# Layer-norm moments of the block epilogue moved from ScalarE accumulations to VectorE reductions, with the squaring on GpSimd and a rescheduled variance step

A Trainium2 kernel in raw Bass, reviewed for correctness before it was run.

## The reference

~~~python
import numpy as np
import jax
import jax.numpy as jnp
def _softmax(x, axis=-1):
    return jax.nn.softmax(x, axis=axis)
def _gelu(x):
    return jax.nn.gelu(x, approximate=True)
def _silu(x):
    return jax.nn.silu(x)
def _sigmoid(x):
    return jax.nn.sigmoid(x)
def _layernorm(x, axis=-1, eps=1e-05):
    m = jnp.mean(x, axis=axis, keepdims=True)
    v = jnp.var(x, axis=axis, keepdims=True)
    return (x - m) / jnp.sqrt(v + eps)
def _scatter_add(tgt, idx, src, axis=0):
    return tgt.at[idx].add(src)
def _segment_sum(src, seg, n):
    return jax.ops.segment_sum(src, seg, n)
kernel_name = 'mk_adj_resnorm_d4_adj_r2_af7c5c'
def setup_inputs(seed: int=0):
    np.random.seed(seed)
    _w = jnp.asarray
    def _rec_inputs():
        import jax
        import jax.numpy as jnp
        _gk = jax.random.key(seed)
        x = -0.006082 + 1.001 * jax.random.normal(jax.random.fold_in(_gk, 1), (4096, 64), jnp.float32)
        _w = (1.0 + jnp.arange(4096, dtype=jnp.float32)) ** (-0.5)
        _w = _w / _w.mean()
        _pij = jnp.clip(0.000976562 * _w[:, None] * _w[None, :], 0.0, 1.0)
        _a = jax.random.uniform(jax.random.fold_in(_gk, 2), (4096, 4096)) < _pij
        adj = _a.astype(jnp.int32)
        return (x, adj)
    x, adj = _rec_inputs()
    def _L0_gnn_setup():
        import jax, jax.numpy as jnp
        import numpy as np
        ALPHA = 0.2
        NEG_INF = -9000000000000000.0
        key = jax.random.key(seed)
        k1, k2, k3, k4 = jax.random.split(key, 4)
        N, F_IN, F_OUT = (512, 64, 64)
        h = jax.random.normal(k1, (N, F_IN), dtype=jnp.float32)
        adj = jax.random.randint(k2, (N, N), 0, 2, dtype=jnp.int32)
        lim_W = 1.414 * np.sqrt(6.0 / (F_IN + F_OUT))
        W = jax.random.uniform(k3, (F_IN, F_OUT), minval=-lim_W, maxval=lim_W, dtype=jnp.float32)
        lim_a = 1.414 * np.sqrt(6.0 / (2 * F_OUT + 1))
        a = jax.random.uniform(k4, (2 * F_OUT, 1), minval=-lim_a, maxval=lim_a, dtype=jnp.float32)
        return {'h': h, 'adj': adj, 'W': W, 'a': a}
    _L0_gnn_all = _L0_gnn_setup()
    _L0_gnn_in = {k: v for k, v in _L0_gnn_all.items() if k in ('W', 'a')}
    del _L0_gnn_all
    def _L1_gnn_setup():
        import jax, jax.numpy as jnp
        import numpy as np
        N = 4096
        F_IN = 64
        F_OUT = 64
        NEG_SLOPE = 0.01
        MASK_FILL = -1000000000000.0
        key = jax.random.key(seed)
        k1, k2, k3, k4 = jax.random.split(key, 4)
        x = jax.random.normal(k1, (N, F_IN), dtype=jnp.float32)
        adj_matrix = jax.random.randint(k2, (N, N), 0, 2, dtype=jnp.int32)
        W = jax.random.normal(k3, (F_IN, F_OUT), dtype=jnp.float32) * (1.0 / np.sqrt(F_IN))
        a = jax.random.normal(k4, (2 * F_IN, 1), dtype=jnp.float32) * (1.0 / np.sqrt(2 * F_IN))
        return {'x': x, 'adj_matrix': adj_matrix, 'W': W, 'a': a}
    _L1_gnn_all = _L1_gnn_setup()
    _L1_gnn_in = {k: v for k, v in _L1_gnn_all.items() if k in ('W', 'a')}
    del _L1_gnn_all
    def _L2_gnn_setup():
        import jax, jax.numpy as jnp
        import numpy as np
        N = 4096
        D = 64
        NEG_INF = -9000000000000000.0
        LEAKY_SLOPE = 0.01
        key = jax.random.key(seed)
        k1, k2, k3 = jax.random.split(key, 3)
        h = jax.random.normal(k1, (N, D), dtype=jnp.float32)
        adj = jax.random.randint(k2, (N, N), 0, 2, dtype=jnp.int32)
        bound = float(np.sqrt(6.0 / (2 * D + 1)))
        a = jax.random.uniform(k3, (2 * D, 1), dtype=jnp.float32, minval=-bound, maxval=bound)
        return {'h': h, 'adj': adj, 'a': a}
    _L2_gnn_all = _L2_gnn_setup()
    _L2_gnn_in = {k: v for k, v in _L2_gnn_all.items() if k in ('a',)}
    del _L2_gnn_all
    def _L3_gnn_setup():
        import jax, jax.numpy as jnp
        import numpy as np
        ALPHA = 0.2
        NEG_BIG = jnp.float32(-9000000000000000.0)
        key = jax.random.key(seed)
        k1, k2, k3, k4 = jax.random.split(key, 4)
        N, F_IN, F_OUT = (4096, 64, 64)
        inputs = jax.random.normal(k1, (N, F_IN), dtype=jnp.float32)
        adj = jax.random.randint(k2, (N, N), 0, 2, dtype=jnp.int32)
        gain = 1.414
        lim_w = gain * np.sqrt(6.0 / (F_IN + F_OUT))
        W = jax.random.uniform(k3, (F_IN, F_OUT), dtype=jnp.float32, minval=-lim_w, maxval=lim_w)
        lim_a = gain * np.sqrt(6.0 / (2 * F_OUT + 1))
        a = jax.random.uniform(k4, (2 * F_OUT, 1), dtype=jnp.float32, minval=-lim_a, maxval=lim_a)
        return {'inputs': inputs, 'adj': adj, 'W': W, 'a': a}
    _L3_gnn_all = _L3_gnn_setup()
    _L3_gnn_in = {k: v for k, v in _L3_gnn_all.items() if k in ('W', 'a')}
    del _L3_gnn_all
    return {'x': x, 'adj': adj, 'L0_gnn_W': _L0_gnn_in['W'], 'L0_gnn_a': _L0_gnn_in['a'], 'L1_gnn_W': _L1_gnn_in['W'], 'L1_gnn_a': _L1_gnn_in['a'], 'L2_gnn_a': _L2_gnn_in['a'], 'L3_gnn_W': _L3_gnn_in['W'], 'L3_gnn_a': _L3_gnn_in['a']}
def reference(x, adj, L0_gnn_W, L0_gnn_a, L1_gnn_W, L1_gnn_a, L2_gnn_a, L3_gnn_W, L3_gnn_a):
    import jax
    import jax.numpy as jnp
    def _L0_gnn_ref(h, adj, W, a):
        import jax, jax.numpy as jnp
        import numpy as np
        ALPHA = 0.2
        NEG_INF = -9000000000000000.0
        F_OUT = W.shape[1]
        Wh = h @ W
        a1, a2 = (a[:F_OUT, 0], a[F_OUT:, 0])
        e = (Wh @ a1)[:, None] + (Wh @ a2)[None, :]
        e = jax.nn.leaky_relu(e, negative_slope=ALPHA)
        scores = jnp.where(adj > 0, e, jnp.float32(NEG_INF))
        attention = jax.nn.softmax(scores, axis=1)
        h_prime = attention @ Wh
        return jax.nn.elu(h_prime)
    def _L1_gnn_ref(x, adj_matrix, W, a):
        import jax, jax.numpy as jnp
        import numpy as np
        N = 4096
        F_IN = 64
        F_OUT = 64
        NEG_SLOPE = 0.01
        MASK_FILL = -1000000000000.0
        h = x @ W
        a1 = a[:F_OUT, 0]
        a2 = a[F_OUT:, 0]
        f1 = h @ a1
        f2 = h @ a2
        e = jax.nn.leaky_relu(f1[:, None] + f2[None, :], NEG_SLOPE)
        e = jnp.where(adj_matrix > 0, e, MASK_FILL)
        attention = jax.nn.softmax(e, axis=1)
        h_prime = attention @ h
        return jax.nn.elu(h_prime)
    def _L2_gnn_ref(h, adj, a):
        import jax, jax.numpy as jnp
        import numpy as np
        N = 4096
        D = 64
        NEG_INF = -9000000000000000.0
        LEAKY_SLOPE = 0.01
        a1 = a[:D, 0]
        a2 = a[D:, 0]
        src = h @ a1
        dst = h @ a2
        e = src[:, None] + dst[None, :]
        e = jnp.where(e > 0, e, LEAKY_SLOPE * e)
        e = jnp.where(adj > 0, e, NEG_INF)
        attention = jax.nn.softmax(e, axis=1)
        h_prime = attention @ h
        return h_prime
    def _L3_gnn_ref(inputs, adj, W, a):
        import jax, jax.numpy as jnp
        import numpy as np
        ALPHA = 0.2
        NEG_BIG = jnp.float32(-9000000000000000.0)
        Wh = inputs @ W
        F_out = W.shape[1]
        a_src = a[:F_out, 0]
        a_dst = a[F_out:, 0]
        e = (Wh @ a_src)[:, None] + (Wh @ a_dst)[None, :]
        e = jnp.where(e > 0, e, ALPHA * e)
        scores = jnp.where(adj > 0, e, NEG_BIG)
        attention = jax.nn.softmax(scores, axis=1)
        h_prime = attention @ Wh
        return jax.nn.elu(h_prime)
    x = _layernorm(x + _L0_gnn_ref(x, adj, L0_gnn_W, L0_gnn_a), axis=-1)
    x = _layernorm(x + _L1_gnn_ref(x, adj, L1_gnn_W, L1_gnn_a), axis=-1)
    x = _layernorm(x + _L2_gnn_ref(x, adj, L2_gnn_a), axis=-1)
    x = _layernorm(x + _L3_gnn_ref(x, adj, L3_gnn_W, L3_gnn_a), axis=-1)
    return x
_drawn_inputs = setup_inputs
def setup_inputs(seed=0):
    import zlib
    import numpy as np
    out = dict(_drawn_inputs(seed))
    spreads = {}
    factors = {}
    for name, (base, spread) in spreads.items():
        noise = np.random.default_rng([zlib.crc32(name.encode()), seed]).standard_normal(out[name].shape)
        drawn = base * np.exp(spread * noise) if base else spread * noise
        out[name] = jnp.asarray(drawn.astype(out[name].dtype))
    for name, factor in factors.items():
        out[name] = (out[name] * factor).astype(out[name].dtype)
    return out
~~~

## The kernel before

This version passed the check below.

Parts that the change does not touch are left out, as marked.

~~~python
from contextlib import ExitStack
import concourse.bass as bass
from concourse import mybir
from concourse.alu_op_type import AluOpType as ALU
ACT = mybir.ActivationFunctionType
AX_X = mybir.AxisListType.X
F32 = mybir.dt.float32
F16 = mybir.dt.float16
FP8 = mybir.dt.float8e4
U8 = mybir.dt.uint8
U32 = mybir.dt.uint32
I32 = mybir.dt.int32
RMAX = bass.bass_isa.ReduceOp.max
P = 128
N = 4096
D = 64
L = 4
NB = N // P
G = 8
GB = NB // G
GN = N // G
SLOPES = (0.2, 0.01, 0.01, 0.2)
HAS_ELU = (1.0, 1.0, 0.0, 1.0)
EPS = 1e-5
EDGE = 2.0
EDGE_BYTE = 64.0
EDGE_WORD = 0x40404040
S_COL, D_COL, H_COL = 0, 1, 2
PW = H_COL + D
EPI = 11
CT = 2
NC = NB // CT
ERING = 2
TRING = 4
SRING = 3
AHEAD = 12
VT = 4
NV = NB // VT
EARLY = 24
XPARTS = 4
BANKS = 7
F = D + 1
UP = 128.0
LOW = 4096.0
MAX_RANGE = 18.0
MAX_ABOVE = 2.0
MAX_SQUARE = 4761.0
K = 2.0 ** 40
ACT_TILES_FIRST = (2, 2, 1, 2)
ACT_TILES = (1, 1, 1, 2)
SETUP_AT = (1, 2, 3, 4, 6, 8, 9, 10, 11)
COPY_AT = (7, 9, 13)
EVACUATE_AT = 3
HSUM_AT, HCOPY_AT = 1, 3
RECIP_AT, EXP_AT, ELU_AT, MOMENTS_AT = 8, 11, 11, 14
MOMENTS_SOON = 12
EXP_LATE, ELU_LATE = 11, 11
DMAX_AT, V_AT = 8, 11
SPLIT_AT, LOWS_AT = (12, 13, 14, 15), (14, 15)
SHIFT_AT, LOW6_AT = 8, 12
LATE_AT = 13
class Bag:
    pass
def place(nc, ctx):
    m = Bag()
    def sb(name, shape, dt):
        return ctx.enter_context(nc.sbuf_tensor(name, shape, dt))
    m.mask = sb("mask", [P, G, NB, GN], FP8)
    m.x = sb("x", [P, NB, D], F32)
    m.stage = sb("stage", [P, SRING, CT, GN], I32)
    m.proj = sb("proj", [P, NB, PW + 1], F32)
    m.shared = sb("shared", [P, 2 * VT * F], F32)
    m.xT = m.shared[0:D, 0:GN]
    m.t2 = m.shared[:, 0:GB * D].rearrange("p (b n) -> p b n", b=GB)
    m.squared = m.t2
    m.vals = sb("vals", [P, NB * 4 * F], F16)
    m.srow = sb("srow", [P, G, GN], F32)
    m.steps = sb("steps", [P, TRING, CT, GN], FP8)
    m.edges = sb("edges", [P, ERING, 2, CT, GN], FP8)
    m.nd = sb("nd", [P, GB, F], F32)
    m.sums = sb("sums", [P, 4, GB, F], F32)
    low = m.sums[:, 2:4, :, :].rearrange("p a b n -> p (a b n)")
    m.t0 = low[:, 0:GB * F].rearrange("p (b n) -> p b n", b=GB)
    m.t1 = low[:, GB * F:GB * (F + D)].rearrange("p (b n) -> p b n", b=GB)
    m.small = sb("small", [P, 8, GB], F32)
    m.halfneg = sb("halfneg", [P, GB], F32)
    m.ident = sb("ident", [P, P], F32)
# ... lines 88 to 96 left out
    m.ps = ctx.enter_context(nc.psum_tensor("ps", [P, 8, 512], F32))
# ... lines 98 to 101 left out
def general(nc, m, x, out):
    with ExitStack() as ctx:
        def sem(name):
            return ctx.enter_context(nc.semaphore("g_" + name))
# ... lines 106 to 205 left out
        def _(act):
            bad = act.value_load(m.bad[0:1, 0:1], min_val=0, max_val=1)
            with act.If(bad > 0):
                with act.Fori(0, L) as l:
# ... lines 210 to 225 left out
                    with act.Fori(0, G) as g:
# ... lines 227 to 229 left out
                        nc.scalar.copy(rows, m.ps[:, 4:6, :]).then_inc(rows_ready, 1)
                        act.wait_ge(rows_ready, k + 1)
                        apart(act, k)
                        with act.Fori(0, NB // 2) as pair:
                            t = 2 * pair
                            for u in range(2):
                                n = k * NB + t + u
                                nc.scalar.activation(score[:, u, :], rows[:, 1, :], ACT.Identity,
                                                     bias=dslope[:, bass.ds(t + u, 1)]).then_inc(low_ready, 1)
                            for u in range(2):
                                n = k * NB + t + u
                                act.wait_ge(score_ready, n + 1)
                                apart(act, n)
                                nc.scalar.activation(prob[:, u, :], score[:, u, :], ACT.Exp).then_inc(exp_ready, 1)
                            act.wait_ge(exp_ready, k * NB + t + 2)
                            apart(act, k)
                            act.wait_ge(prob_used, k * NB + t + 2)
                            apart(act, k)
                        act.wait_ge(epi.x_ready, k + 1)
                        apart(act, k)
                        nc.scalar.copy(m.nd[:], m.ps[:, 6, 0:GB * (D + 1)].rearrange("p (b n) -> p b n", b=GB)
                                       ).then_inc(epi.nd_ready, 1)
                        epilogue_exp(nc, act, m, epi, k)
                        epilogue_moments(nc, act, m, epi, k)
        @block.vector
        def _(dve):
            bad = dve.value_load(m.bad[0:1, 0:1], min_val=0, max_val=1)
            with dve.If(bad > 0):
                with dve.Fori(0, L) as l:
                    nc.vector.tensor_copy(m.wcur[:], m.wall[:, bass.ds(l, 1), :].rearrange("p a n -> p (a n)"))
                    nc.vector.tensor_copy(m.pcur[:], m.par[:, bass.ds(l, 1), :].rearrange("p a n -> p (a n)")
                                          ).then_inc(par_ready, 1)
                    dve.wait_ge(par_ready, l + 1)
                    apart(dve, l)
                    dve.wait_ge(proj_ready, l * G + G)
                    apart(dve, l)
                    nc.vector.tensor_scalar(dneg, dcol, -1.0, None, ALU.mult).then_inc(dve_step, 1)
                    nc.vector.tensor_scalar(dslope, dcol, slope, None, ALU.mult)
                    dve.wait_ge(dve_step, l * 3 + 1)
                    apart(dve, l)
                    nc.vector.tensor_reduce(dnegmax, dneg, op=ALU.max, axis=AX_X).then_inc(dve_step, 1)
                    dve.wait_ge(dmin_ready, l + 1)
                    apart(dve, l)
                    nc.vector.tensor_scalar(dshift, dcol, dmin_neg, 1.0, ALU.add, ALU.add).then_inc(dve_step, 1)
                    dve.wait_ge(dve_step, l * 3 + 3)
                    apart(dve, l)
                    with dve.Fori(0, G) as g:
# ... lines 277 to 280 left out
                        with dve.Fori(0, NB) as t:
                            nc.vector.scalar_tensor_tensor(
                                acc, mask8[:, bass.ds(g, 1), bass.ds(t, 1), :].rearrange("p a b n -> p (a b n)"),
                                dshift[:, bass.ds(t, 1)], acc, ALU.mult, ALU.max).then_inc(acc_step, 1)
                            dve.wait_ge(acc_step, k * NB + t + 1)
                            apart(dve, k)
                        dve.wait_ge(accT_in_psum, k + 1)
                        apart(dve, k)
                        nc.vector.tensor_reduce(mu, m.ps[:, 3, :].rearrange("p (b n) -> p b n", b=GB),
                                                op=ALU.max, axis=AX_X).then_inc(chain, 1)
                        dve.wait_ge(chain, k * 7 + 2)
                        apart(dve, k)
                        nc.vector.tensor_scalar(q2, mu, 1.0 / EDGE_BYTE, dmin_neg, ALU.mult, ALU.subtract
                                                ).then_inc(chain, 1)
                        dve.wait_ge(chain, k * 7 + 3)
                        apart(dve, k)
                        nc.vector.scalar_tensor_tensor(q, q2, -1.0, scol[:, bass.ds(g * GB, GB)], ALU.add, ALU.add
                                                       ).then_inc(chain, 1)
                        dve.wait_ge(chain, k * 7 + 4)
                        apart(dve, k)
                        nc.vector.scalar_tensor_tensor(top, q, slope, q, ALU.mult, ALU.max).then_inc(chain, 1)
                        dve.wait_ge(chain, k * 7 + 5)
                        apart(dve, k)
                        nc.vector.tensor_tensor(r1, scol[:, bass.ds(g * GB, GB)], top, ALU.subtract)
                        nc.vector.scalar_tensor_tensor(r2, scol[:, bass.ds(g * GB, GB)], slope, top, ALU.mult,
                                                       ALU.subtract).then_inc(chain, 1)
                        dve.wait_ge(chain, k * 7 + 6)
                        apart(dve, k)
                        for r, col in enumerate((r1, r2)):
                            for b in range(GB):
                                last = nc.vector.tensor_scalar(diag[:, r, b * P:(b + 1) * P], m.ident[:], col[:, b:b + 1],
                                                               None, ALU.mult)
                        last.then_inc(chain, 1)
                        dve.wait_ge(rows_ready, k + 1)
                        apart(dve, k)
                        with dve.Fori(0, NB // 2) as pair:
                            t = 2 * pair
                            for u in range(2):
                                n = k * NB + t + u
                                dve.wait_ge(low_ready, n + 1)
                                apart(dve, n)
                                nc.vector.scalar_tensor_tensor(score[:, u, :], rows[:, 0, :], dcol[:, bass.ds(t + u, 1)],
                                                               score[:, u, :], ALU.add, ALU.max).then_inc(score_ready, 1)
                            for u in range(2):
                                n = k * NB + t + u
                                dve.wait_ge(exp_ready, n + 1)
                                apart(dve, n)
                                nc.vector.scalar_tensor_tensor(
                                    prob[:, u, :],
                                    mask8[:, bass.ds(g, 1), bass.ds(t + u, 1), :].rearrange("p a b n -> p (a b n)"),
                                    3.2e38 / EDGE_BYTE, prob[:, u, :], ALU.mult, ALU.min).then_inc(prob_ready, 1)
                        epilogue_recip(nc, dve, m, epi, k)
                        epilogue_elu(nc, dve, m, epi, k)
        @block.gpsimd
        def _(pool):
            bad = pool.value_load(m.bad[0:1, 0:1], min_val=0, max_val=1)
            with pool.If(bad > 0):
                pool.wait_ge(x_loaded, 16)
                nc.gpsimd.sem_inc(epi.x_ready, 1)
                with pool.Fori(0, L) as l:
                    pool.wait_ge(dve_step, l * 3 + 2)
                    apart(pool, l)
                    nc.gpsimd.partition_all_reduce(dmin_neg, dnegmax, P, RMAX).then_inc(dmin_ready, 1)
                    pool.wait_ge(hsum_ready, l + 1)
                    apart(pool, l)
                    with pool.Fori(0, G) as g:
                        k = l * G + g
                        x_g = m.x[:, bass.ds(g * GB, GB), :]
                        epilogue_empty_rows(nc, pool, m, epi, k)
                        epilogue_quotient(nc, pool, m, epi, k, x_g)
                        epilogue_norm(nc, pool, m, epi, k, x_g)
        @block.sync
        def _(sp):
            bad = sp.value_load(m.bad[0:1, 0:1], min_val=0, max_val=1)
            with sp.If(bad > 0):
                sp.dma_start(m.x[:], x.rearrange("(b p) f -> p b f", p=P)).then_inc(x_loaded, 16)
                sp.wait_ge(epi.x_ready, L * G + 1)
                sp.dma_start(out.rearrange("(b p) f -> p b f", p=P), m.x[:]).then_inc(out_done, 16)
                sp.wait_ge(out_done, 16)
def epilogue_semaphores(sem):
    e = Bag()
    e.nd_ready = sem("nd_ready")
    e.pool_step = sem("pool_step")
    e.recip_ready = sem("recip_ready")
    e.exp_min = sem("exp_min")
    e.elu_step = sem("elu_step")
    e.sum_ready = sem("sum_ready")
    e.var_ready = sem("var_ready")
    e.x_ready = sem("x_ready")
    return e
def wide(v):
    return v.unsqueeze(2).to_broadcast([P, GB, D])
def epilogue_empty_rows(nc, pool, m, e, k):
    zero = m.small[:, 0, :]
    pool.wait_ge(e.nd_ready, k + 1)
    apart(pool, k)
    nc.gpsimd.tensor_scalar(zero, m.nd[:, :, D], 0.0, None, ALU.is_equal).then_inc(e.pool_step, 1)
    pool.wait_ge(e.pool_step, k * EPI + 1)
    apart(pool, k)
    nc.gpsimd.tensor_tensor(m.t0, zero.unsqueeze(2).to_broadcast([P, GB, D + 1]),
                            m.hsum[:].unsqueeze(1).to_broadcast([P, GB, D + 1]), ALU.mult).then_inc(e.pool_step, 1)
    pool.wait_ge(e.pool_step, k * EPI + 2)
    apart(pool, k)
    nc.gpsimd.tensor_tensor(m.nd[:], m.nd[:], m.t0, ALU.add).then_inc(e.pool_step, 1)
def epilogue_quotient(nc, pool, m, e, k, x):
    recip = m.small[:, 1, :]
    h = m.t0[:, :, 0:D]
    pool.wait_ge(e.recip_ready, k + 1)
    apart(pool, k)
    nc.gpsimd.tensor_tensor(h, m.nd[:, :, 0:D], wide(recip), ALU.mult).then_inc(e.pool_step, 1)
    pool.wait_ge(e.pool_step, k * EPI + 4)
    apart(pool, k)
    nc.gpsimd.tensor_scalar(m.t1, h, 0.0, None, ALU.min).then_inc(e.pool_step, 1)
    nc.gpsimd.tensor_tensor(m.nd[:, :, 0:D], x, h, ALU.add).then_inc(e.pool_step, 1)
def epilogue_norm(nc, pool, m, e, k, x):
    s = m.small
    total, negmean, sqsum, var, rstd = (s[:, n, :] for n in range(2, 7))
    y = m.nd[:, :, 0:D]
    pool.wait_ge(e.sum_ready, k + 1)
    apart(pool, k)
    nc.gpsimd.tensor_scalar(negmean, total, -1.0 / D, 0.0, ALU.mult, ALU.add).then_inc(e.pool_step, 1)
    pool.wait_ge(e.pool_step, k * EPI + 7)
    apart(pool, k)
    nc.gpsimd.tensor_tensor(m.t1, y, wide(negmean), ALU.add).then_inc(e.pool_step, 1)
    pool.wait_ge(e.var_ready, k + 1)
    apart(pool, k)
    nc.gpsimd.tensor_scalar(var, sqsum, 1.0 / D, EPS, ALU.mult, ALU.add).then_inc(e.pool_step, 1)
    pool.wait_ge(e.pool_step, k * EPI + 9)
    apart(pool, k)
    nc.gpsimd.tensor_tensor(rstd, var, m.halfneg[:], ALU.pow).then_inc(e.pool_step, 1)
    pool.wait_ge(e.pool_step, k * EPI + 10)
    apart(pool, k)
    nc.gpsimd.tensor_tensor(x, m.t1, wide(rstd), ALU.mult).then_inc(e.pool_step, 1)
    pool.wait_ge(e.pool_step, k * EPI + 11)
    apart(pool, k)
    nc.gpsimd.sem_inc(e.x_ready, 1)
def epilogue_exp(nc, act, m, e, k):
    act.wait_ge(e.pool_step, k * EPI + 5)
    apart(act, k)
    nc.scalar.activation(m.t2, m.t1, ACT.Exp).then_inc(e.exp_min, 1)
def epilogue_moments(nc, act, m, e, k):
    total, negmean, sqsum = (m.small[:, n, :] for n in (2, 3, 4))
    y = m.nd[:, :, 0:D]
    act.wait_ge(e.elu_step, k * 2 + 2)
    apart(act, k)
    for b in range(GB):
        last = nc.scalar.activation(m.t2[:, b, :], y[:, b, :], ACT.Identity, accum_out=total[:, b:b + 1])
    last.then_inc(e.sum_ready, 1)
    act.wait_ge(e.pool_step, k * EPI + 7)
    apart(act, k)
    act.wait_ge(e.sum_ready, k + 1)
    apart(act, k)
    for b in range(GB):
        last = nc.scalar.activation(m.t2[:, b, :], y[:, b, :], ACT.Square, bias=negmean[:, b:b + 1],
                                    accum_out=sqsum[:, b:b + 1])
    last.then_inc(e.var_ready, 1)
def epilogue_recip(nc, dve, m, e, k):
    dve.wait_ge(e.pool_step, k * EPI + 3)
    apart(dve, k)
    nc.vector.reciprocal(m.small[:, 1, :], m.nd[:, :, D]).then_inc(e.recip_ready, 1)
def epilogue_elu(nc, dve, m, e, k):
    y = m.nd[:, :, 0:D]
    dve.wait_ge(e.exp_min, k + 1)
    apart(dve, k)
    dve.wait_ge(e.pool_step, k * EPI + 6)
    apart(dve, k)
    nc.vector.scalar_tensor_tensor(m.t1, m.t2, -1.0, m.t1, ALU.add, ALU.subtract).then_inc(e.elu_step, 1)
    dve.wait_ge(e.elu_step, k * 2 + 1)
    apart(dve, k)
    nc.vector.scalar_tensor_tensor(y, m.t1, m.pcur[:, 1:2], y, ALU.mult, ALU.add).then_inc(e.elu_step, 1)
    dve.wait_ge(e.elu_step, k * 2 + 2)
    apart(dve, k)
def fast(nc, m, x_in, adjT, ws, wTs, avecs, out):
    with ExitStack() as ctx:
        def sem(name):
            return ctx.enter_context(nc.semaphore("f_" + name))
        x_loaded = [sem(f"x_loaded{n}") for n in range(XPARTS)]
        w_loaded = sem("w_loaded")
        adj_loaded = [sem(f"adj_loaded{n}") for n in range(SRING)]
        zeroed = sem("zeroed")
        ident_ready = sem("ident_ready")
        const_ready = sem("const_ready")
        wa_in_psum = sem("wa_in_psum")
        wa_ready = sem("wa_ready")
        w_ready = sem("w_ready")
        masked = sem("masked")
        i_xT_in_psum = sem("i_xT_in_psum")
        i_xT_ready = [sem("i_xT_act"), sem("i_xT_dve")]
        i_proj_in_psum = sem("i_proj_in_psum")
        i_proj_ready = sem("i_proj_ready")
        i_srow_in_psum = sem("i_srow_in_psum")
        i_srow_ready = sem("i_srow_ready")
        xT_in_psum = sem("xT_in_psum")
        xT_ready = sem("xT_ready")
        proj_in_psum = sem("proj_in_psum")
        proj_ready = sem("proj_ready")
# ... lines 477 to 506 left out
        ROW = 5
# ... lines 508 to 515 left out
        factors = m.cols[:, 5:9, :]
        hpart = m.nd[:]
        slope = m.pcur[:, 0:1]
        fsquare = m.stats[:, 0:G]
# ... lines 520 to 525 left out
        def values32(k, first):
            flat = m.sums[:] if first else m.stage[:].bitcast(F32)
            flat = flat.rearrange("p a b n -> p (a b n)")
            n = k % slots(first)
            return flat[:, n * VT * 2 * F:(n + 1) * VT * 2 * F].rearrange("p (t n) -> p t n", t=VT)
        def slots(first):
            return 2 if first else 4
        def dm_step(l, part):
            return 3 * l - 1 + part
# ... lines 535 to 539 left out
        def act_tiles(c, first):
            return ACT_TILES[c % 4] if not first else ACT_TILES_FIRST[c % 4]
        def dve_steps(l, g, c, first):
            def made(first, chunks):
                return sum(act_tiles(n, first) < CT for n in range(chunks))
            here = g * made(first, NC) + made(first, c + 1)
            return here if first else (l - 1) * (G * made(False, NC)) + (G * made(True, NC) + here)
        def d_column(g, last_layer):
            return dlast if g == G - 1 and not last_layer else dneg
        @block.sync
        def _(sp):
# ... lines 551 to 571 left out
        def _(pe):
            pe.wait_ge(w_loaded, 160)
            pe.wait_ge(ident_ready, 1)
            for l in range(L):
                wt = m.ident[0:D, 0:D] if l == 2 else wT[:, (0, 1, None, 2)[l], :]
                last = nc.tensor.matmul(m.ps[0:D, 0, 2 * l:2 * l + 2], wt, avec[:, l, :], start=True, stop=True,
                                        skip_group_check=True)
# ... lines 579 to 634 left out
            def layer(l, first, last_layer):
                if first:
                    spread_dmax(l)
                for g in range(G):
                    for c in range(NC):
# ... lines 640 to 647 left out
                        for t, b in tiles:
# ... lines 649 to 653 left out
                            elif t == 0 and not first:
                                pe.wait_ge(sums_read, l * NB - GB + block_i % GB + 1 if block_i < GB else l * NB)
                                apart(pe, l)
                            i = slice(b * P, (b + 1) * P)
# ... lines 658 to 695 left out
        def _(act):
# ... lines 697 to 699 left out
            def squares(g):
                return nc.scalar.activation(m.squared, m.proj[:, g * GB:(g + 1) * GB, H_COL:PW], ACT.Square,
                                            accum_out=fsquare[:, g:g + 1])
            def steps(l, g, c, first, last_layer):
                n = (l * G + g) * NC + c
# ... lines 705 to 720 left out
                for u in range(act_tiles(c, first)):
                    t = c * CT + u
                    last = nc.scalar.activation(m.steps[:, c % TRING, u, :], m.srow[:, g, :], ACT.Relu, scale=-1.0,
                                                bias=d_column(g, last_layer)[:, t:t + 1], saturate=False)
                last.then_inc(step_act, 1)
            for g in range(0, G, 2):
# ... lines 727 to 736 left out
            def make_v(l, part, first):
                t = slice(0, NB) if first else (slice(0, EARLY), slice(EARLY, EARLY + GB), slice(EARLY + GB, NB))[part]
                act.wait_ge(dm_ready, 1 if first else dm_step(l, part))
                apart(act, l)
                nc.scalar.activation(v[:, t], dm[:, t], ACT.Exp)
                nc.scalar.activation(vs[:, t], dm[:, t], ACT.Exp, scale=slope).then_inc(exp_ready, 1)
                act.wait_ge(exp_ready, 1 if first else dm_step(l, part))
                apart(act, l)
                nc.scalar.activation(m.cols[:, 3:5, t], m.cols[:, 3:5, t], ACT.Copy, scale=UP * LOW).then_inc(v_ready, 1)
# ... lines 746 to 793 left out
            def layer(l, first, last_layer):
                for g in range(G):
                    k = l * G + g - 1
                    early = g == G - 1 and not last_layer
                    for c in range(NC):
                        steps(l, g, c, first, last_layer)
# ... lines 800 to 803 left out
                            if c % 2 == 0 and c // 2 + 1 < NV:
                                split(l, c // 2 + 1, True)
                            if c == NC - 2:
                                row_exponentials(l)
                            continue
                        if g == 0 and c < 2:
                            split(l, EARLY // VT - 2 + c, False)
                        if c == EVACUATE_AT:
                            evacuate(k, (g - 1) % G)
                        if g == 1 and c == HCOPY_AT:
                            act.wait_ge(hsum_in_psum, l + 1)
                            apart(act, l)
                            nc.scalar.copy(m.hsum[:], m.ps[:, 7, 256:256 + F]).then_inc(hsum_ready, 1)
                        if c in COPY_AT and g == 0:
                            copies(l - 1, k - 1, G - 2, COPY_AT.index(c))
                        if c in COPY_AT and g >= 2 and not last_layer:
                            copies(l, k - 1, g - 2, COPY_AT.index(c))
                        if g == 0 and c == V_AT:
                            make_v(l, 1, False)
                        if early and c == V_AT:
                            make_v(l + 1, 0, False)
                        if early and c in SPLIT_AT:
                            split(l + 1, SPLIT_AT.index(c), False)
                        if c == (EXP_AT if not early else EXP_LATE):
                            epilogue_exp(nc, act, m, epi, k)
                        if g == 0 and c == V_AT + 1:
                            split(l, NV - 2, False)
                        if c == (MOMENTS_AT if g >= 1 else MOMENTS_SOON):
                            epilogue_moments(nc, act, m, epi, k)
                        if g == 0 and c == LATE_AT:
                            for step in range(3):
                                copies(l - 1, k, G - 1, step)
                            make_v(l, 2, False)
                            split(l, NV - 1, False)
                    if g == 0 and not first:
                        row_exponentials(l)
            layers(act, layer)
            evacuate(L * G - 1, G - 1)
            epilogue_exp(nc, act, m, epi, L * G - 1)
            epilogue_moments(nc, act, m, epi, L * G - 1)
        @block.vector
        def _(dve):
            nc.vector.memset(m.ones[:], 1.0)
            nc.vector.memset(m.halfneg[:], -0.5)
            nc.vector.memset(m.proj[:, :, PW], 1.0)
            nc.vector.memset(bad, 0.0)
            for l in range(L):
                nc.vector.memset(m.par[:, l, 0:1], SLOPES[l])
                last = nc.vector.memset(m.par[:, l, 1:2], HAS_ELU[l])
            last.then_inc(const_ready, 1)
            dve.wait_ge(const_ready, 1)
            def make_mask(n):
                if n < G * NC:
                    c = n % NC
                    dve.wait_ge(adj_loaded[n % SRING], 16 * (n // SRING + 1))
                    nc.vector.tensor_scalar(m.mask[:, n // NC, c * CT:(c + 1) * CT, :], m.stage[:, n % SRING, :, :],
                                            0, EDGE, ALU.is_gt, ALU.mult, saturate=False).then_inc(masked, 1)
            def param(col, l):
                return nc.vector.tensor_copy(m.pcur[:, col:col + 1],
                                             m.par[:, bass.ds(l, 1), col:col + 1].rearrange("p a n -> p (a n)"))
            def weights(l):
                return nc.vector.tensor_copy(m.wcur[:], m.wall[:, bass.ds(l, 1), :].rearrange("p a n -> p (a n)"))
            dve.wait_ge(ident_ready, 1)
# ... lines 867 to 882 left out
            for g in range(G):
                dve.wait_ge(i_srow_in_psum, g + 1)
                nc.vector.tensor_scalar(m.srow[:, g, :], m.ps[:, g, :], K, None, ALU.mult).then_inc(i_srow_ready, 1)
            for n in range(AHEAD // 2, AHEAD):
                make_mask(n)
            def find_dmax(blocks):
                nc.vector.tensor_reduce(dmax, m.proj[:, 0:blocks, D_COL], op=ALU.max, axis=AX_X
                                        ).then_inc(dmax_ready, 1)
            def find_shift(l):
                dve.wait_ge(dmax_in_psum, l + 1)
                apart(dve, l)
                nc.vector.tensor_reduce(shift, m.ps[:, 7, 0:P], op=ALU.max, axis=AX_X).then_inc(shift_ready, 1)
                dve.wait_ge(shift_ready, l + 1)
                apart(dve, l)
            def subtract_shift(t):
                nc.vector.tensor_scalar(dneg[:, t], m.proj[:, t, D_COL], -K, None, ALU.mult)
                nc.vector.tensor_scalar(dm[:, t], m.proj[:, t, D_COL], shift, None, ALU.subtract).then_inc(dm_ready, 1)
            def low_part(l, k, first):
# ... lines 901 to 903 left out
                nc.vector.scalar_tensor_tensor(
                    vals[:, k * VT:(k + 1) * VT, 2:4, :].rearrange("p t k n -> p t (k n)"),
                    vals[:, k * VT:(k + 1) * VT, 0:2, :].rearrange("p t k n -> p t (k n)"),
                    -LOW, values32(k, first), ALU.mult, ALU.add).then_inc(low_ready, 1)
            def row_factors(l):
                nc.vector.tensor_scalar(q, m.proj[:, :, S_COL], shift, None, ALU.add).then_inc(row_step, 1)
                nc.vector.tensor_reduce(edge_cases[:, 0:1], dm, op=ALU.max, axis=AX_X)
                dve.wait_ge(row_step, l * ROW + 1)
                apart(dve, l)
                nc.vector.scalar_tensor_tensor(top, q, slope, q, ALU.mult, ALU.max).then_inc(row_step, 1)
                nc.vector.tensor_reduce(edge_cases[:, 1:2], dm, op=ALU.min, axis=AX_X)
                dve.wait_ge(row_step, l * ROW + 2)
                apart(dve, l)
                nc.vector.scalar_tensor_tensor(us, q, slope, top, ALU.mult, ALU.subtract)
                nc.vector.tensor_tensor(u, q, top, ALU.subtract).then_inc(row_step, 1)
                nc.vector.tensor_reduce(edge_cases[:, 2:3], fsquare, op=ALU.max, axis=AX_X).then_inc(row_step, 1)
                dve.wait_ge(row_step, l * ROW + 4)
                apart(dve, l)
# ... lines 922 to 926 left out
                apart(dve, l)
                nc.vector.tensor_reduce(bad, over, op=ALU.max, axis=AX_X)
            def low_factors(l):
                dve.wait_ge(u_ready, l + 1)
                apart(dve, l)
                nc.vector.tensor_scalar(q, u, 1.0 / LOW, None, ALU.mult)
                nc.vector.tensor_scalar(top, us, 1.0 / LOW, None, ALU.mult).then_inc(factors_ready, 1)
            def steps(l, g, c, first, last_layer):
                n = (l * G + g) * NC + c
# ... lines 936 to 938 left out
                if act_tiles(c, first) < CT:
# ... lines 940 to 942 left out
                    for u in range(act_tiles(c, first), CT):
                        t = c * CT + u
                        last = nc.vector.tensor_scalar(m.steps[:, c % TRING, u, :], m.srow[:, g, :],
                                                       d_column(g, last_layer)[:, t:t + 1], EDGE, ALU.is_lt, ALU.mult,
                                                       saturate=False)
                    last.then_inc(step_dve, 1)
# ... lines 949 to 967 left out
            def layer(l, first, last_layer):
# ... lines 969 to 977 left out
                for g in range(G):
                    k = l * G + g - 1
                    early = g == G - 1 and not last_layer
                    for c in range(NC):
                        if first:
# ... lines 983 to 1026 left out
                                dve.wait_ge(square_ready, l * G + G)
                                apart(dve, l)
                                row_factors(l)
                                if not last_layer:
                                    weights(l + 1).then_inc(w_ready, 1)
                        if g == 1 and c == 0:
                            low_factors(l)
                        if g == G - 3 and c == 0 and not last_layer:
                            nc.vector.tensor_copy(dlast, dneg).then_inc(dlast_ready, 1)
                        if early:
                            if c == DMAX_AT - 1:
                                dve.wait_ge(proj_ready, l * G + G - 2)
                                apart(dve, l)
                                param(0, l + 1)
                                find_dmax(EARLY)
                            if c == DMAX_AT + 1:
                                find_shift(l + 1)
                                subtract_shift(slice(0, EARLY))
                            if c in LOWS_AT:
                                low_part(l + 1, LOWS_AT.index(c), False)
                        if not first or g >= 1:
                            if c == RECIP_AT:
                                epilogue_recip(nc, dve, m, epi, k)
                            if c == (ELU_AT if not early else ELU_LATE):
                                epilogue_elu(nc, dve, m, epi, k)
            layers(dve, layer)
            epilogue_recip(nc, dve, m, epi, L * G - 1)
            epilogue_elu(nc, dve, m, epi, L * G - 1)
            dve.wait_ge(row_step, L * ROW)
            nc.vector.tensor_copy(over[:, 0:1], bad).then_inc(bad_ready, 1)
            dve.wait_ge(bad_in_psum, 1)
            nc.vector.tensor_scalar(m.bad[:], m.ps[:, 7, 0:1], 0.5, None, ALU.is_gt).then_inc(bad_ready, 1)
            dve.wait_ge(bad_ready, 2)
        @block.gpsimd
        def _(pool):
            nc.gpsimd.memset(m.ident[:], 0.0).then_inc(zeroed, 1)
            pool.wait_ge(zeroed, 1)
            nc.gpsimd.affine_select(out=m.ident[:], in_=m.ident[:], compare_op=ALU.not_equal, fill=1.0, base=0,
                                    pattern=[[-1, P]], channel_multiplier=1).then_inc(ident_ready, 1)
            pool.wait_ge(const_ready, 1)
            def values(l, k, first):
                n = l * NV + k
                t = slice(k * VT, (k + 1) * VT)
                part = 0 if k < EARLY // VT else k - EARLY // VT + 1
                pool.wait_ge(v_ready, 1 if first else dm_step(l, part))
                apart(pool, l)
                if k >= slots(first) or not first:
                    pool.wait_ge(low_ready, n - slots(first) + 1)
                    apart(pool, n)
                for c, col in enumerate((v, vs)):
                    last = nc.gpsimd.tensor_tensor(values32(k, first)[:, :, c * F:(c + 1) * F], m.proj[:, t, H_COL:],
                                                   col[:, t].unsqueeze(2).to_broadcast([P, VT, F]), ALU.mult)
                last.then_inc(val_ready, 1)
            def sum_features(l):
                for g in range(1, G):
                    a = m.proj[:, 0:GB, H_COL:] if g == 1 else hpart
                    if g >= 2:
                        pool.wait_ge(hpart_step, l * G + g - 1)
                        apart(pool, l)
                    nc.gpsimd.tensor_tensor(hpart, a, m.proj[:, g * GB:(g + 1) * GB, H_COL:], ALU.add
                                            ).then_inc(hpart_step, 1 if g < G - 1 else 2)
            def add_sums(k, g):
                pool.wait_ge(sums_read, (k + 1) * GB)
                apart(pool, k)
                high, low = m.sums[:, 0:2, :, :], m.sums[:, 2:4, :, :]
                nc.gpsimd.tensor_tensor(m.sums[:], m.sums[:], factors[:, :, g * GB:(g + 1) * GB].unsqueeze(3).to_broadcast(
                    [P, 4, GB, F]), ALU.mult).then_inc(add_step, 1)
                pool.wait_ge(add_step, k * 2 + 1)
                apart(pool, k)
                nc.gpsimd.tensor_tensor(high, high, low, ALU.add).then_inc(add_step, 1)
                pool.wait_ge(add_step, k * 2 + 2)
                apart(pool, k)
                nc.gpsimd.tensor_tensor(m.nd[:], m.sums[:, 0, :, :], m.sums[:, 1, :, :], ALU.add
                                        ).then_inc(epi.nd_ready, 1)
            def layer(l, first, last_layer):
                for g in range(G):
                    k = l * G + g - 1
                    early = g == G - 1 and not last_layer
                    if g == 0 and first:
                        for n in range(NV):
# ... lines 1107 to 1118 left out
                    if g == 0:
                        values(l, NV - 2, False)
                    if early:
                        if first:
                            pool.wait_ge(masked, G * NC)
# ... lines 1124 to 1126 left out
                    if g == 0:
                        values(l, NV - 1, False)
                        sum_features(l)
                    if early:
                        for n in range(3, EARLY // VT):
                            values(l + 1, n, False)
# ... lines 1133 to 1144 left out
def kernel(x, adj, L0_gnn_W, L0_gnn_a, L1_gnn_W, L1_gnn_a, L2_gnn_a, L3_gnn_W, L3_gnn_a):
# ... lines 1146 to 1155 left out
    for name, value in given.items():
        a = _np.ascontiguousarray(value)
        arrays[f"in_{name}_dram"] = a
        args.append(nc.dram_tensor(f"in_{name}_dram", a.shape, _mybir.dt.from_np(a.dtype), kind="ExternalInput").ap())
    out = nc.dram_tensor("out_0_dram", (4096, 64), _mybir.dt.float32, kind="ExternalOutput").ap()
# ... lines 1161 to 1164 left out
~~~

## The change

The epilogue no longer spends two sets of four ScalarE activations per row group on the sum and the squared deviations. VectorE reduces the row sum directly after the ELU. GpSimd squares the centred values into the free `t0` buffer, and a second VectorE reduction, `epilogue_variance`, gives the variance sum. `EPI` grows to 12 for the extra GpSimd step, and the variance is scheduled two chunks after the ELU so that GpSimd has time to centre and square.

~~~diff
--- before.py
+++ after.py
@@ -26,9 +26,9 @@
 EDGE_BYTE = 64.0
 EDGE_WORD = 0x40404040
 S_COL, D_COL, H_COL = 0, 1, 2
 PW = H_COL + D
-EPI = 11
+EPI = 12
 CT = 2
 NC = NB // CT
 ERING = 2
 TRING = 4
@@ -51,11 +51,9 @@
 SETUP_AT = (1, 2, 3, 4, 6, 8, 9, 10, 11)
 COPY_AT = (7, 9, 13)
 EVACUATE_AT = 3
 HSUM_AT, HCOPY_AT = 1, 3
-RECIP_AT, EXP_AT, ELU_AT, MOMENTS_AT = 8, 11, 11, 14
-MOMENTS_SOON = 12
-EXP_LATE, ELU_LATE = 11, 11
+RECIP_AT, EXP_AT, ELU_AT, VARIANCE_AT = 8, 11, 11, 13
 DMAX_AT, V_AT = 8, 11
 SPLIT_AT, LOWS_AT = (12, 13, 14, 15), (14, 15)
 SHIFT_AT, LOW6_AT = 8, 12
 LATE_AT = 13
@@ -249,9 +247,8 @@
                         apart(act, k)
                         nc.scalar.copy(m.nd[:], m.ps[:, 6, 0:GB * (D + 1)].rearrange("p (b n) -> p b n", b=GB)
                                        ).then_inc(epi.nd_ready, 1)
                         epilogue_exp(nc, act, m, epi, k)
-                        epilogue_moments(nc, act, m, epi, k)
         @block.vector
         def _(dve):
             bad = dve.value_load(m.bad[0:1, 0:1], min_val=0, max_val=1)
             with dve.If(bad > 0):
@@ -330,8 +327,9 @@
                                     mask8[:, bass.ds(g, 1), bass.ds(t + u, 1), :].rearrange("p a b n -> p (a b n)"),
                                     3.2e38 / EDGE_BYTE, prob[:, u, :], ALU.mult, ALU.min).then_inc(prob_ready, 1)
                         epilogue_recip(nc, dve, m, epi, k)
                         epilogue_elu(nc, dve, m, epi, k)
+                        epilogue_variance(nc, dve, m, epi, k)
         @block.gpsimd
         def _(pool):
             bad = pool.value_load(m.bad[0:1, 0:1], min_val=0, max_val=1)
             with pool.If(bad > 0):
@@ -401,40 +399,27 @@
     nc.gpsimd.tensor_scalar(negmean, total, -1.0 / D, 0.0, ALU.mult, ALU.add).then_inc(e.pool_step, 1)
     pool.wait_ge(e.pool_step, k * EPI + 7)
     apart(pool, k)
     nc.gpsimd.tensor_tensor(m.t1, y, wide(negmean), ALU.add).then_inc(e.pool_step, 1)
+    pool.wait_ge(e.pool_step, k * EPI + 8)
+    apart(pool, k)
+    nc.gpsimd.tensor_tensor(m.t0[:, :, 0:D], m.t1, m.t1, ALU.mult).then_inc(e.pool_step, 1)
     pool.wait_ge(e.var_ready, k + 1)
     apart(pool, k)
     nc.gpsimd.tensor_scalar(var, sqsum, 1.0 / D, EPS, ALU.mult, ALU.add).then_inc(e.pool_step, 1)
-    pool.wait_ge(e.pool_step, k * EPI + 9)
+    pool.wait_ge(e.pool_step, k * EPI + 10)
     apart(pool, k)
     nc.gpsimd.tensor_tensor(rstd, var, m.halfneg[:], ALU.pow).then_inc(e.pool_step, 1)
-    pool.wait_ge(e.pool_step, k * EPI + 10)
+    pool.wait_ge(e.pool_step, k * EPI + 11)
     apart(pool, k)
     nc.gpsimd.tensor_tensor(x, m.t1, wide(rstd), ALU.mult).then_inc(e.pool_step, 1)
-    pool.wait_ge(e.pool_step, k * EPI + 11)
+    pool.wait_ge(e.pool_step, k * EPI + 12)
     apart(pool, k)
     nc.gpsimd.sem_inc(e.x_ready, 1)
 def epilogue_exp(nc, act, m, e, k):
     act.wait_ge(e.pool_step, k * EPI + 5)
     apart(act, k)
     nc.scalar.activation(m.t2, m.t1, ACT.Exp).then_inc(e.exp_min, 1)
-def epilogue_moments(nc, act, m, e, k):
-    total, negmean, sqsum = (m.small[:, n, :] for n in (2, 3, 4))
-    y = m.nd[:, :, 0:D]
-    act.wait_ge(e.elu_step, k * 2 + 2)
-    apart(act, k)
-    for b in range(GB):
-        last = nc.scalar.activation(m.t2[:, b, :], y[:, b, :], ACT.Identity, accum_out=total[:, b:b + 1])
-    last.then_inc(e.sum_ready, 1)
-    act.wait_ge(e.pool_step, k * EPI + 7)
-    apart(act, k)
-    act.wait_ge(e.sum_ready, k + 1)
-    apart(act, k)
-    for b in range(GB):
-        last = nc.scalar.activation(m.t2[:, b, :], y[:, b, :], ACT.Square, bias=negmean[:, b:b + 1],
-                                    accum_out=sqsum[:, b:b + 1])
-    last.then_inc(e.var_ready, 1)
 def epilogue_recip(nc, dve, m, e, k):
     dve.wait_ge(e.pool_step, k * EPI + 3)
     apart(dve, k)
     nc.vector.reciprocal(m.small[:, 1, :], m.nd[:, :, D]).then_inc(e.recip_ready, 1)
@@ -449,8 +434,13 @@
     apart(dve, k)
     nc.vector.scalar_tensor_tensor(y, m.t1, m.pcur[:, 1:2], y, ALU.mult, ALU.add).then_inc(e.elu_step, 1)
     dve.wait_ge(e.elu_step, k * 2 + 2)
     apart(dve, k)
+    nc.vector.tensor_reduce(m.small[:, 2, :], y, op=ALU.add, axis=AX_X).then_inc(e.sum_ready, 1)
+def epilogue_variance(nc, dve, m, e, k):
+    dve.wait_ge(e.pool_step, k * EPI + 9)
+    apart(dve, k)
+    nc.vector.tensor_reduce(m.small[:, 4, :], m.t0[:, :, 0:D], op=ALU.add, axis=AX_X).then_inc(e.var_ready, 1)
 def fast(nc, m, x_in, adjT, ws, wTs, avecs, out):
     with ExitStack() as ctx:
         def sem(name):
             return ctx.enter_context(nc.semaphore("f_" + name))
@@ -823,14 +813,12 @@
                         if early and c == V_AT:
                             make_v(l + 1, 0, False)
                         if early and c in SPLIT_AT:
                             split(l + 1, SPLIT_AT.index(c), False)
-                        if c == (EXP_AT if not early else EXP_LATE):
+                        if c == EXP_AT:
                             epilogue_exp(nc, act, m, epi, k)
                         if g == 0 and c == V_AT + 1:
                             split(l, NV - 2, False)
-                        if c == (MOMENTS_AT if g >= 1 else MOMENTS_SOON):
-                            epilogue_moments(nc, act, m, epi, k)
                         if g == 0 and c == LATE_AT:
                             for step in range(3):
                                 copies(l - 1, k, G - 1, step)
                             make_v(l, 2, False)
@@ -839,9 +827,8 @@
                         row_exponentials(l)
             layers(act, layer)
             evacuate(L * G - 1, G - 1)
             epilogue_exp(nc, act, m, epi, L * G - 1)
-            epilogue_moments(nc, act, m, epi, L * G - 1)
         @block.vector
         def _(dve):
             nc.vector.memset(m.ones[:], 1.0)
             nc.vector.memset(m.halfneg[:], -0.5)
@@ -1046,13 +1033,16 @@
                                 low_part(l + 1, LOWS_AT.index(c), False)
                         if not first or g >= 1:
                             if c == RECIP_AT:
                                 epilogue_recip(nc, dve, m, epi, k)
-                            if c == (ELU_AT if not early else ELU_LATE):
+                            if c == ELU_AT:
                                 epilogue_elu(nc, dve, m, epi, k)
+                            if c == VARIANCE_AT:
+                                epilogue_variance(nc, dve, m, epi, k)
             layers(dve, layer)
             epilogue_recip(nc, dve, m, epi, L * G - 1)
             epilogue_elu(nc, dve, m, epi, L * G - 1)
+            epilogue_variance(nc, dve, m, epi, L * G - 1)
             dve.wait_ge(row_step, L * ROW)
             nc.vector.tensor_copy(over[:, 0:1], bad).then_inc(bad_ready, 1)
             dve.wait_ge(bad_in_psum, 1)
             nc.vector.tensor_scalar(m.bad[:], m.ps[:, 7, 0:1], 0.5, None, ALU.is_gt).then_inc(bad_ready, 1)
~~~

## The check

The check is the build for the chip, then a run in the instruction-level simulator with its race detector on. The run must end, and the outputs must be finite and agree with the reference within bounds. The ways it can end:

A. it passes
B. a data race: two accesses to the same memory (SBUF, PSUM or DRAM) that nothing orders, a PSUM bank conflict among them
C. a semaphore race: a wait that different increments can meet, or an increment or clear that is not ordered with a wait and can change what the wait sees
D. deadlock or hang: instructions wait on each other for ever, whether the build finds the cycle, the simulator stops, or the run times out
E. NaN or inf turns up in an output or on the way
F. wrong values: finite, but they differ from the reference by more than the check allows
G. a read of memory that was never written or still holds another tile's data, or an access out of bounds
H. the build refuses the kernel: no space, an operand or instruction that the hardware rules do not allow, or a check of the builder such as low-precision accumulation
I. the chip stops the program with an error

## The review, before the run

**`pool_step` counts.** Per trip, `epilogue_empty_rows` gives 1–3 and `epilogue_quotient` gives 4–6. `epilogue_norm` gives negmean 7, `t1` 8, square 9, var 10, rstd 11 and x 12. The total is 12, equal to `EPI`. The waits +8, +9, +10, +11 and +12 each name the right producer. The waits at +3, +5 and +6 are unchanged.

**`sum_ready`, `var_ready`, `elu_step`.** VectorE adds 1, 1 and 2 per trip. GpSimd waits for `k + 1` on the first two, and only VectorE visibly waits on `elu_step`. The tail after `layers(dve, layer)` calls recip, elu and variance once each for the last k. Counts are safe.

**`t0`.** `h` is last read by steps 5 and 6. The square writes it after `pool_step >= k*EPI + 8`. VectorE reads it after +9, and `var_ready` precedes steps 10–12 and `x_ready`. `t0` and `t1` alias `sums[:, 2:4]`. Step 12 always read `t1`, so the guard on `evacuate` must already cover the whole epilogue.

**`t1`, `nd`, `small`.** The sum reduce reads `y` after VectorE's own wait on `elu_step`, `k * 2 + 2`. GpSimd overwrites `t1` only after `sum_ready`. The next trip's writes to `small` rows 2 and 4 follow `(k+1)*EPI + 6` and `+ 9`. All are ordered.

**`t2`, `squared`, `xT`.** ScalarE loses its wait on `elu_step`, so its next write to `shared` needs another order.
- The next `epilogue_exp` waits on GpSimd steps that follow `sum_ready`, hence follow the ELU.
- An `xT` copy waits on a transpose of x that needs `x_ready`.
- A small doubt remains for `squares`.

**Shapes and numerics.** [P, GB, D] reduced along X gives [P, GB] in fp32. The centred two-pass variance is the reference formula.

**Schedule at a layer boundary (g == 0, l >= 1).** This deserves the least trust.
- Here k = l*G - 1, the last row group of the previous layer. The new layer needs its projection: ScalarE at `LATE_AT = 13` runs `copies(l - 1, k, G - 1, step)`, then `make_v(l, 2, False)`.
- The copies need x of group k, so they need step 12, `var_ready`, and VectorE's `epilogue_variance(k)`.
- `make_v(l, 2)` waits for `dm_ready` of 3l + 1. That is VectorE's third `subtract_shift` of the layer, on blocks 28–31. It must itself wait for that group's projection.
- `subtract_shift` for those blocks is in the omitted part of the VectorE loop, which stands before the epilogue calls of the same iteration.
- It cannot come much later than c = 13. ScalarE issues its steps for c = 14 only after `make_v(l, 2)` returns. Every chunk has at least one ScalarE tile (`ACT_TILES = (1, 1, 1, 2)`), so VectorE cannot form the edges of c = 14 before then.
- `if c == VARIANCE_AT:` is the last statement of iteration 13. If the late shift is at c = 12 or 13, VectorE waits for the projection before it issues the variance reduction. GpSimd waits for `var_ready`, TensorE for `x_ready`, ScalarE for the transpose, and VectorE for ScalarE. The cycle is closed.

The old code avoided this with `MOMENTS_SOON = 12`: at g == 0 the moments ran on ScalarE before c = 13, and VectorE's part ended at c = 11. The change drops that special case. Only a VectorE loop with the late shift at c = 14, before the edges of that chunk, would escape.

For g >= 1 no cycle appears. At the early group, GpSimd's first three values for the next layer wait on `make_v` at c = 11 and on old `low_ready` counts, neither of which needs the variance.

Chances: A 21%, B 10%, C 2%, D 60%, E 1%, F 3%, G 1%, H 2%, I 0%.

Forecast: D

## The result

The version deadlocked.

~~~text
DeadlockException: Deadlock detected!
simulate(): machine quiescent with 5 timeline(s) still parked — deadlock:
  core 0 I-11819: parked on SemWait { wait: SyncWait { sync_type: semaphore, id: 125, ant_name: Some("f_proj_ready"), wait_mode: sem_ge_reg, wait_value: None, wait_reg: Some("DVE_tmp_11512") }, receive_overhead_ns: 11 }
  core 0 I-15395: parked on SemWait { wait: SyncWait { sync_type: semaphore, id: 157, ant_name: Some("f_var_ready"), wait_mode: sem_ge_reg, wait_value: None, wait_reg: Some("Pool_tmp_15326") }, receive_overhead_ns: 8 }
  core 0 I-3266: parked on SemWait { wait: SyncWait { sync_type: semaphore, id: 158, ant_name: Some("f_x_ready"), wait_mode: sem_ge_reg, wait_value: None, wait_reg: Some("PE_tmp_2913") }, receive_overhead_ns: 12 }
  core 0 I-445: parked on SemWait { wait: SyncWait { sync_type: semaphore, id: 158, ant_name: Some("f_x_ready"), wait_mode: sem_ge_imm, wait_value: Some(25), wait_reg: None }, receive_overhead_ns: 0 }
  core 0 I-8854: parked on SemWait { wait: SyncWait { sync_type: semaphore, id: 122, ant_name: Some("f_xT_in_psum"), wait_mode: sem_ge_reg, wait_value: None, wait_reg: Some("Activation_tmp_8681") }, receive_overhead_ns: 4 }
  Core 0: PL waits for DVE, DVE waits for ACT, ACT waits for PE, PE waits for PL.
  The program has branches, so an instruction said to be still to come may never run.
  Core 0: PL is stuck at I-15395 (EventSemaphore, just before kernel.py:408): f_var_ready (Sem157) is 7 and must be >= 8. DVE I-11838 (TensorReduce, kernel.py:442) would add 1, but comes 12 instructions after I-11819, where DVE is stuck; 16 more instructions would add to it.
  Core 0: DVE is stuck at I-11819 (EventSemaphore, just before kernel.py:885): f_proj_ready (Sem125) is 7 and must be >= 8. ACT I-8802 (TensorCopy, kernel.py:688) adds 1 on each pass of its loop, and ACT is stuck in that loop at I-8854; 9 more instructions would add to it.
  Core 0: ACT is stuck at I-8854 (EventSemaphore, just before kernel.py:765): f_xT_in_psum (Sem122) is 7 and must be >= 8. PE I-3056 (Matmult, kernel.py:607) adds 1 on each pass of its loop, and PE is stuck in that loop at I-3266; 9 more instructions would add to it.
  Core 0: PE is stuck at I-3266 (EventSemaphore, just before kernel.py:607): f_x_ready (Sem158) is 7 and must be >= 8. PL I-15410 (EventSemaphore, just after kernel.py:414) would add 1, but comes 9 instructions after I-15395, where PL is stuck; 16 more instructions would add to it.
  ... the rest is left out
~~~

## The repair

A later version passed the same check. Against the failing version:

~~~diff
--- before.py
+++ after.py
@@ -47,18 +47,19 @@
 MAX_SQUARE = 4761.0
 K = 2.0 ** 40
 ACT_TILES_FIRST = (2, 2, 1, 2)
 ACT_TILES = (1, 1, 1, 2)
 SETUP_AT = (1, 2, 3, 4, 6, 8, 9, 10, 11)
 COPY_AT = (7, 9, 13)
 EVACUATE_AT = 3
 HSUM_AT, HCOPY_AT = 1, 3
 RECIP_AT, EXP_AT, ELU_AT, VARIANCE_AT = 8, 11, 11, 13
+VARIANCE_SOON = 12
 DMAX_AT, V_AT = 8, 11
 SPLIT_AT, LOWS_AT = (12, 13, 14, 15), (14, 15)
 SHIFT_AT, LOW6_AT = 8, 12
 LATE_AT = 13
 class Bag:
     pass
 def place(nc, ctx):
     m = Bag()
     def sb(name, shape, dt):
@@ -1030,19 +1031,19 @@
                                 find_shift(l + 1)
                                 subtract_shift(slice(0, EARLY))
                             if c in LOWS_AT:
                                 low_part(l + 1, LOWS_AT.index(c), False)
                         if not first or g >= 1:
                             if c == RECIP_AT:
                                 epilogue_recip(nc, dve, m, epi, k)
                             if c == ELU_AT:
                                 epilogue_elu(nc, dve, m, epi, k)
-                            if c == VARIANCE_AT:
+                            if c == (VARIANCE_AT if g >= 1 else VARIANCE_SOON):
                                 epilogue_variance(nc, dve, m, epi, k)
             layers(dve, layer)
             epilogue_recip(nc, dve, m, epi, L * G - 1)
             epilogue_elu(nc, dve, m, epi, L * G - 1)
             epilogue_variance(nc, dve, m, epi, L * G - 1)
             dve.wait_ge(row_step, L * ROW)
             nc.vector.tensor_copy(over[:, 0:1], bad).then_inc(bad_ready, 1)
             dve.wait_ge(bad_in_psum, 1)
             nc.vector.tensor_scalar(m.bad[:], m.ps[:, 7, 0:1], 0.5, None, ALU.is_gt).then_inc(bad_ready, 1)
~~~

## Which parts matter

Each of these was run through the same check:

- only the part of the repair at lines 56 to 56 (from `DMAX_AT, V_AT = 8, 11`) of the failing version: deadlocked, as before

## Why

**The fault.** It lies in one line of the VectorE loop, `if c == VARIANCE_AT:` with `VARIANCE_AT` equal to 13, which makes no exception for any `g`. At `g == 0` of a layer after the first, that place is too late.

**Which trip.** The message says `f_var_ready` is 7 and must be >= 8. GpSimd waits there for `k + 1`, so k is 7. With `k = l * G + g - 1` and `G = 8`, this is `l = 1`, `g = 0`: the first layer boundary. The epilogue in progress belongs to the last row group of layer 0, whose result layer 1 still has to project.

**The cycle, each engine in its own code order.**
- GpSimd is stuck just before line 408, the `var` step. Its `sem_inc` on `x_ready` comes later in the same epilogue, after x has been written.
- TensorE is stuck on `f_x_ready`, 7 against 8. The matmul that would add to `f_xT_in_psum` comes after that wait.
- ScalarE is stuck on `f_xT_in_psum`, 7 against 8. This fits `copies(l - 1, k, G - 1, step)` at `LATE_AT`, the printed call that passes k = 7. Its copies would add to `f_proj_ready`.
- VectorE is stuck on `f_proj_ready`, 7 against 8, just before line 885. Counting from the printed listing, that is the first statement of `subtract_shift`. The reduction at line 442, which adds to `var_ready`, comes 12 instructions later.

So GpSimd waits for VectorE, VectorE for ScalarE, ScalarE for TensorE, and TensorE for GpSimd.

**Why the earlier version ran.** VectorE's share of the epilogue ended with the ELU at chunk 11. The variance was ScalarE's work, and at `g == 0` it came at `MOMENTS_SOON = 12`, before ScalarE's own late copies at 13. The change moved the variance to VectorE and dropped that special case. VectorE has a wait on the same late projection, and the variance now stood behind it.

**Which chunk holds the wait.** The call that leads to line 885 at `g == 0` is in lines left out, but the runs fix its chunk. The variance call is the last statement of an iteration. At chunk 13 it comes after the wait. At chunk 12 the version passes, so there it comes before it. The wait is therefore issued in iteration 13.

**The repair.** The line `if c == (VARIANCE_AT if g >= 1 else VARIANCE_SOON):` removes the fault. At `g == 0` the reduction is issued at chunk 12, ahead of the wait on the projection. What it waits for, `k * EPI + 9`, needs GpSimd's centring and square. These need the row sum from chunk 11, and nothing of the projection that is still missing. The back edge of the cycle is gone, so this is a cure and does not merely silence the check.

The line `VARIANCE_SOON = 12` only supplies the number. Alone it deadlocked as before, because nothing reads it. The condition without the constant was not run; it would name something undefined.

**What is not wrong in itself.** `EPI = 12`, the square into `t0`, the two reductions and the renumbered waits all stand unchanged in the version that passed. Groups with `g >= 1` keep chunk 13.

**Not settled.** Whether any other place at or before chunk 12 would also serve at `g == 0` was not run. The bodies of the TensorE and ScalarE waits are left out, and their place in the cycle rests on the tool's message.

## On a chip

The same cycle would hang a chip: each engine takes its own instruction stream in order, but for weight loads that TensorE may pull ahead, and synchronises only through semaphores, so all four would wait until the execution timeout. This rests on the wait order in the code and the tool message, and on the Trainium skill's "Debugging Trainium Hangs", which gives an unsatisfiable set of semaphore waits as a cause of hangs at kernel level.

## The review in hindsight

The forecast was right, and the cycle it described is the one the tool printed. The deciding step was to follow the one epilogue whose result the next layer needs at once: "If the late shift is at c = 12 or 13, VectorE waits for the projection before it issues the variance reduction." It reached this without the left-out lines. `make_v(l, 2, False)` at `LATE_AT` needs `dm_ready` of 3l + 1, and every chunk has a ScalarE tile, so the third `subtract_shift` could not come much later than chunk 13.

It also read the removed `MOMENTS_SOON = 12` as the device that had kept the old code free of the cycle, and the repair restores the same exception on VectorE. The review left chunks 12 and 13 open, with 14 as the one way of escape. The failure rules out 14, and the repair that passed rules out 12, since a wait in iteration 12 would still stand before the variance call of that iteration.

## What to carry to other kernels

When work moves from one engine to another, list the waits that stand before its new place in the new engine's instruction stream, and check that none of them needs the moved work's own result by way of other engines. Do this separately for the boundary trips, where one stage's last result feeds the next stage at once. A special-case schedule constant that such a change deletes, here `MOMENTS_SOON`, may be holding an order and not only tuning speed, so find out what it kept ahead of what. Correct increment counts do not rule out a deadlock: the counts here stand unchanged in the version that passed.
